# Moving the per-type adjacency block transposes from TensorE and PSUM to DMA transposes on the ScalarE queue

A Trainium2 kernel in raw Bass, reviewed for correctness before it was run.

## The reference

~~~python
import numpy as np
import jax
import jax.numpy as jnp
def _softmax(x, axis=-1):
    return jax.nn.softmax(x, axis=axis)
def _gelu(x):
    return jax.nn.gelu(x, approximate=True)
def _silu(x):
    return jax.nn.silu(x)
def _sigmoid(x):
    return jax.nn.sigmoid(x)
def _layernorm(x, axis=-1, eps=1e-05):
    m = jnp.mean(x, axis=axis, keepdims=True)
    v = jnp.var(x, axis=axis, keepdims=True)
    return (x - m) / jnp.sqrt(v + eps)
def _scatter_add(tgt, idx, src, axis=0):
    return tgt.at[idx].add(src)
def _segment_sum(src, seg, n):
    return jax.ops.segment_sum(src, seg, n)
kernel_name = 'mk_gnn_resnorm_d4_gnn_r8_da2587'
def setup_inputs(seed: int=0):
    np.random.seed(seed)
    _w = jnp.asarray
    def _rec_inputs():
        import jax
        import jax.numpy as jnp
        _gk = jax.random.key(seed)
        x = -0.0001538 + 1 * jax.random.normal(jax.random.fold_in(_gk, 1), (1536, 512), jnp.float32)
        _s = jax.random.randint(jax.random.fold_in(_gk, 2), (12288,), 0, 1536, jnp.int32)
        _d = jax.random.randint(jax.random.fold_in(_gk, 3), (12288,), 0, 1536, jnp.int32)
        _loop = jnp.arange(1536, dtype=jnp.int32)
        src = jnp.concatenate([_s, _d, _loop])
        dst = jnp.concatenate([_d, _s, _loop])
        _o = jnp.argsort(dst, stable=True)
        src = src[_o]
        dst = dst[_o]
        edge_type_2 = jax.random.randint(jax.random.fold_in(_gk, 14), (26112,), 0, 2, jnp.int32)
        edge_weight = jax.random.uniform(jax.random.fold_in(_gk, 15), (26112,), jnp.float32, 0.0, 0.999998)
        return (x, src, dst, edge_type_2, edge_weight)
    x, src, dst, edge_type_2, edge_weight = _rec_inputs()
    def _L0_gnn_setup():
        import jax, jax.numpy as jnp
        import numpy as np
        N = 1536
        B = 64
        R = 36
        E = 24576
        D_IN = 512
        D_OUT = 512
        P = 256
        D_IMG = 1024
        key = jax.random.key(seed)
        ks = jax.random.split(key, 12)
        def w(k, shape, fan_in):
            return jax.random.normal(k, shape, dtype=jnp.float32) / np.float32(np.sqrt(fan_in))
        return {'h': jax.random.normal(ks[0], (N, D_IN), dtype=jnp.float32), 'img_feats': jax.random.normal(ks[1], (B, R, D_IMG), dtype=jnp.float32), 'batch_ids': jax.random.randint(ks[2], (N,), 0, B, dtype=jnp.int32), 'src': jax.random.randint(ks[3], (E,), 0, N, dtype=jnp.int32), 'dst': jax.random.randint(ks[4], (E,), 0, N, dtype=jnp.int32), 'Wf': w(ks[5], (D_IN, P), D_IN), 'bf': jnp.zeros((P,), jnp.float32), 'Wi': w(ks[6], (D_IMG, P), D_IMG), 'bi': jnp.zeros((P,), jnp.float32), 'Wa': w(ks[7], (P, 1), P), 'ba': jnp.zeros((1,), jnp.float32), 'Wn': w(ks[8], (D_IN, D_OUT), D_IN), 'bn': jnp.zeros((D_OUT,), jnp.float32), 'Wim': w(ks[9], (D_IMG, D_OUT), D_IMG), 'bim': jnp.zeros((D_OUT,), jnp.float32), 'Wap': w(ks[10], (2 * D_OUT, D_OUT), 2 * D_OUT), 'bap': jnp.zeros((D_OUT,), jnp.float32)}
    _L0_gnn_all = _L0_gnn_setup()
    _L0_gnn_in = {k: v for k, v in _L0_gnn_all.items() if k in ('img_feats', 'Wf', 'bf', 'Wi', 'bi', 'Wa', 'ba', 'Wn', 'bn', 'Wim', 'bim', 'Wap', 'bap')}
    del _L0_gnn_all
    def _L1_gnn_setup():
        import jax, jax.numpy as jnp
        import numpy as np
        NUM_RELATIONS = 2
        NUM_BASES = 30
        HIDDEN = 512
        N_NODES = 1250
        N_EDGES = 20000
        def rgcn_gate_layer(x, row, col, edge_type, basis, att, gate_w, root, bias):
            H = x.shape[1]
            w = jnp.einsum('rb,bio->rio', att, basis)
            x_j = x[col]
            msgs = []
            for r in range(NUM_RELATIONS):
                gate = jax.nn.sigmoid(x_j @ gate_w[r, :, 0])
                msgs.append(gate[:, None] * x_j @ w[r])
            msg = jnp.where((edge_type == 0)[:, None], msgs[0], msgs[1])
            agg = jax.ops.segment_sum(msg, row, num_segments=x.shape[0])
            return agg + x @ root + bias
        key = jax.random.key(seed)
        ks = jax.random.split(key, 16)
        H, R, B = (HIDDEN, NUM_RELATIONS, NUM_BASES)
        bound = 1.0 / np.sqrt(B * H)
        u = lambda k, shape: jax.random.uniform(k, shape, jnp.float32, -bound, bound)
        inp = {'x': jax.random.normal(ks[0], (N_NODES, H), jnp.float32), 'edge_index': jax.random.randint(ks[1], (2, N_EDGES), 0, N_NODES, jnp.int32), 'edge_type': jax.random.randint(ks[2], (N_EDGES,), 0, R, jnp.int32), 'basis1': u(ks[3], (B, H, H)), 'att1': u(ks[4], (R, B)), 'gate_w1': u(ks[5], (R, H, 1)), 'root1': u(ks[6], (H, H)), 'bias1': u(ks[7], (H,)), 'basis2': u(ks[8], (B, H, H)), 'att2': u(ks[9], (R, B)), 'gate_w2': u(ks[10], (R, H, 1)), 'root2': u(ks[11], (H, H)), 'bias2': u(ks[12], (H,))}
        return inp
    _L1_gnn_all = _L1_gnn_setup()
    _L1_gnn_in = {k: v for k, v in _L1_gnn_all.items() if k in ('basis1', 'att1', 'gate_w1', 'root1', 'bias1', 'basis2', 'att2', 'gate_w2', 'root2', 'bias2')}
    del _L1_gnn_all
    def _L2_gnn_setup():
        import jax, jax.numpy as jnp
        import numpy as np
        N, E, F, H, L = (1250, 20000, 512, 512, 5)
        def _gin_layer(h, src, dst, W, b, e, num_nodes):
            agg = jax.ops.segment_sum(h[src], dst, num_segments=num_nodes)
            z = (1.0 + e) * h + agg
            return jax.nn.relu(z @ W + b)
        key = jax.random.key(seed)
        ks = jax.random.split(key, 6)
        x = jax.random.normal(ks[0], (N, F), dtype=jnp.float32)
        edge_index = jax.random.randint(ks[1], (2, E), 0, N, dtype=jnp.int64)
        W1 = jax.random.normal(ks[2], (F, H), dtype=jnp.float32) * (1.0 / np.sqrt(F))
        b1 = jnp.zeros((H,), dtype=jnp.float32)
        Ws = jax.random.normal(ks[3], (L - 1, H, H), dtype=jnp.float32) * (1.0 / np.sqrt(H))
        bs = jnp.zeros((L - 1, H), dtype=jnp.float32)
        eps = jnp.zeros((L,), dtype=jnp.float32)
        return {'x': x, 'edge_index': edge_index, 'W1': W1, 'b1': b1, 'Ws': Ws, 'bs': bs, 'eps': eps}
    _L2_gnn_all = _L2_gnn_setup()
    _L2_gnn_in = {k: v for k, v in _L2_gnn_all.items() if k in ('W1', 'b1', 'Ws', 'bs', 'eps')}
    del _L2_gnn_all
    def _L3_gnn_setup():
        import jax, jax.numpy as jnp
        import numpy as np
        N_NODES = 6250
        key = jax.random.key(seed)
        k1, k2, k3, k4, k5 = jax.random.split(key, 5)
        N, E, DIN, DOUT = (N_NODES, 200000, 512, 512)
        x = jax.random.normal(k1, (N, DIN), dtype=jnp.float32)
        weight = jax.random.normal(k2, (DIN, DOUT), dtype=jnp.float32) * (1.0 / np.sqrt(DIN))
        bias = jax.random.normal(k3, (DOUT,), dtype=jnp.float32) * 0.02
        edge_index = jax.random.randint(k4, (2, E), 0, N, dtype=jnp.int64)
        edge_vals = jax.random.uniform(k5, (E,), dtype=jnp.float32)
        return {'x': x, 'weight': weight, 'bias': bias, 'edge_index': edge_index, 'edge_vals': edge_vals}
    _L3_gnn_all = _L3_gnn_setup()
    _L3_gnn_in = {k: v for k, v in _L3_gnn_all.items() if k in ('weight', 'bias')}
    del _L3_gnn_all
    return {'x': x, 'src': src, 'dst': dst, 'edge_type_2': edge_type_2, 'edge_weight': edge_weight, 'L0_gnn_img_feats': _L0_gnn_in['img_feats'], 'L0_gnn_Wf': _L0_gnn_in['Wf'], 'L0_gnn_bf': _L0_gnn_in['bf'], 'L0_gnn_Wi': _L0_gnn_in['Wi'], 'L0_gnn_bi': _L0_gnn_in['bi'], 'L0_gnn_Wa': _L0_gnn_in['Wa'], 'L0_gnn_ba': _L0_gnn_in['ba'], 'L0_gnn_Wn': _L0_gnn_in['Wn'], 'L0_gnn_bn': _L0_gnn_in['bn'], 'L0_gnn_Wim': _L0_gnn_in['Wim'], 'L0_gnn_bim': _L0_gnn_in['bim'], 'L0_gnn_Wap': _L0_gnn_in['Wap'], 'L0_gnn_bap': _L0_gnn_in['bap'], 'L1_gnn_basis1': _L1_gnn_in['basis1'], 'L1_gnn_att1': _L1_gnn_in['att1'], 'L1_gnn_gate_w1': _L1_gnn_in['gate_w1'], 'L1_gnn_root1': _L1_gnn_in['root1'], 'L1_gnn_bias1': _L1_gnn_in['bias1'], 'L1_gnn_basis2': _L1_gnn_in['basis2'], 'L1_gnn_att2': _L1_gnn_in['att2'], 'L1_gnn_gate_w2': _L1_gnn_in['gate_w2'], 'L1_gnn_root2': _L1_gnn_in['root2'], 'L1_gnn_bias2': _L1_gnn_in['bias2'], 'L2_gnn_W1': _L2_gnn_in['W1'], 'L2_gnn_b1': _L2_gnn_in['b1'], 'L2_gnn_Ws': _L2_gnn_in['Ws'], 'L2_gnn_bs': _L2_gnn_in['bs'], 'L2_gnn_eps': _L2_gnn_in['eps'], 'L3_gnn_weight': _L3_gnn_in['weight'], 'L3_gnn_bias': _L3_gnn_in['bias']}
def reference(x, src, dst, edge_type_2, edge_weight, L0_gnn_img_feats, L0_gnn_Wf, L0_gnn_bf, L0_gnn_Wi, L0_gnn_bi, L0_gnn_Wa, L0_gnn_ba, L0_gnn_Wn, L0_gnn_bn, L0_gnn_Wim, L0_gnn_bim, L0_gnn_Wap, L0_gnn_bap, L1_gnn_basis1, L1_gnn_att1, L1_gnn_gate_w1, L1_gnn_root1, L1_gnn_bias1, L1_gnn_basis2, L1_gnn_att2, L1_gnn_gate_w2, L1_gnn_root2, L1_gnn_bias2, L2_gnn_W1, L2_gnn_b1, L2_gnn_Ws, L2_gnn_bs, L2_gnn_eps, L3_gnn_weight, L3_gnn_bias):
    import jax
    import jax.numpy as jnp
    def _L0_gnn_ref(h, img_feats, batch_ids, src, dst, Wf, bf, Wi, bi, Wa, ba, Wn, bn, Wim, bim, Wap, bap):
        import jax, jax.numpy as jnp
        import numpy as np
        N = 1536
        B = 64
        R = 36
        E = 24576
        D_IN = 512
        D_OUT = 512
        P = 256
        D_IMG = 1024
        node_proj = h @ Wf + bf
        img_proj = img_feats @ Wi + bi
        img_proj_n = img_proj[batch_ids]
        logits = (jnp.tanh(node_proj[:, None, :] + img_proj_n) @ Wa)[..., 0] + ba[0]
        att = jax.nn.softmax(logits, axis=1)
        img_n = img_feats[batch_ids]
        img = jnp.einsum('nr,nrd->nd', att, img_n)
        h1 = h @ Wn + bn
        neigh = jax.ops.segment_sum(h1[src], dst, num_segments=N)
        msg = neigh + img @ Wim + bim
        out = jax.nn.relu(jnp.concatenate([msg, h1], axis=1) @ Wap + bap)
        return out
    def _L1_gnn_ref(x, edge_index, edge_type, basis1, att1, gate_w1, root1, bias1, basis2, att2, gate_w2, root2, bias2):
        import jax, jax.numpy as jnp
        import numpy as np
        NUM_RELATIONS = 2
        NUM_BASES = 30
        HIDDEN = 512
        N_NODES = 1250
        N_EDGES = 20000
        def rgcn_gate_layer(x, row, col, edge_type, basis, att, gate_w, root, bias):
            H = x.shape[1]
            w = jnp.einsum('rb,bio->rio', att, basis)
            x_j = x[col]
            msgs = []
            for r in range(NUM_RELATIONS):
                gate = jax.nn.sigmoid(x_j @ gate_w[r, :, 0])
                msgs.append(gate[:, None] * x_j @ w[r])
            msg = jnp.where((edge_type == 0)[:, None], msgs[0], msgs[1])
            agg = jax.ops.segment_sum(msg, row, num_segments=x.shape[0])
            return agg + x @ root + bias
        row, col = (edge_index[0], edge_index[1])
        h = jax.nn.relu(rgcn_gate_layer(x, row, col, edge_type, basis1, att1, gate_w1, root1, bias1))
        out = rgcn_gate_layer(h, row, col, edge_type, basis2, att2, gate_w2, root2, bias2)
        return out
    def _L2_gnn_ref(x, edge_index, W1, b1, Ws, bs, eps):
        import jax, jax.numpy as jnp
        import numpy as np
        N, E, F, H, L = (1250, 20000, 512, 512, 5)
        def _gin_layer(h, src, dst, W, b, e, num_nodes):
            agg = jax.ops.segment_sum(h[src], dst, num_segments=num_nodes)
            z = (1.0 + e) * h + agg
            return jax.nn.relu(z @ W + b)
        src, dst = (edge_index[0], edge_index[1])
        num_nodes = x.shape[0]
        h = _gin_layer(x, src, dst, W1, b1, eps[0], num_nodes)
        for i in range(Ws.shape[0]):
            h = _gin_layer(h, src, dst, Ws[i], bs[i], eps[i + 1], num_nodes)
        return jax.nn.log_softmax(h, axis=1)
    def _L3_gnn_ref(x, weight, bias, edge_index, edge_vals):
        import jax, jax.numpy as jnp
        import numpy as np
        N_NODES = 6250
        support = x @ weight
        dst, src = (edge_index[0], edge_index[1])
        msgs = support[src] * edge_vals[:, None]
        out = jax.ops.segment_sum(msgs, dst, num_segments=x.shape[0])
        return out + bias
    edge_index = jnp.stack([src, dst])
    batch0 = jnp.zeros((1536,), jnp.int32)
    x = _layernorm(x + _L0_gnn_ref(x, L0_gnn_img_feats, batch0, src, dst, L0_gnn_Wf, L0_gnn_bf, L0_gnn_Wi, L0_gnn_bi, L0_gnn_Wa, L0_gnn_ba, L0_gnn_Wn, L0_gnn_bn, L0_gnn_Wim, L0_gnn_bim, L0_gnn_Wap, L0_gnn_bap), axis=-1)
    x = _layernorm(x + _L1_gnn_ref(x, edge_index, edge_type_2, L1_gnn_basis1, L1_gnn_att1, L1_gnn_gate_w1, L1_gnn_root1, L1_gnn_bias1, L1_gnn_basis2, L1_gnn_att2, L1_gnn_gate_w2, L1_gnn_root2, L1_gnn_bias2), axis=-1)
    x = _layernorm(x + _L2_gnn_ref(x, edge_index, L2_gnn_W1, L2_gnn_b1, L2_gnn_Ws, L2_gnn_bs, L2_gnn_eps), axis=-1)
    x = _layernorm(x + _L3_gnn_ref(x, L3_gnn_weight, L3_gnn_bias, edge_index, edge_weight), axis=-1)
    return x
_drawn_inputs = setup_inputs
def setup_inputs(seed=0):
    import zlib
    import numpy as np
    out = dict(_drawn_inputs(seed))
    spreads = {'L0_gnn_bf': (0.0, 2.0),
     'L0_gnn_bi': (0.0, 2.0),
     'L0_gnn_bn': (0.0, 0.1),
     'L0_gnn_bim': (0.0, 0.1),
     'L0_gnn_bap': (0.0, 0.1),
     'L2_gnn_b1': (0.0, 0.491),
     'L2_gnn_bs': (0.0, 2.0),
     'L2_gnn_eps': (0.0, 2.0)}
    factors = {'L0_gnn_Wf': 64.0,
     'L1_gnn_basis1': 8.0,
     'L1_gnn_att1': 8.0,
     'L1_gnn_gate_w1': 8.0,
     'L1_gnn_root1': 8.0,
     'L1_gnn_bias1': 8.0,
     'L1_gnn_basis2': 8.0,
     'L1_gnn_att2': 8.0,
     'L1_gnn_gate_w2': 8.0,
     'L1_gnn_root2': 4.991,
     'L1_gnn_bias2': 4.741,
     'L3_gnn_bias': 8.0,
     'L0_gnn_Wi': 8.0,
     'L0_gnn_Wa': 8.0}
    for name, (base, spread) in spreads.items():
        noise = np.random.default_rng([zlib.crc32(name.encode()), seed]).standard_normal(out[name].shape)
        drawn = base * np.exp(spread * noise) if base else spread * noise
        out[name] = jnp.asarray(drawn.astype(out[name].dtype))
    for name, factor in factors.items():
        out[name] = (out[name] * factor).astype(out[name].dtype)
    return out
~~~

## The kernel before

This version passed the check below.

Parts that the change does not touch are left out, as marked.

~~~python
import concourse.bass as bass
from concourse import mybir
from contextlib import ExitStack
F32, F16, BF16 = mybir.dt.float32, mybir.dt.float16, mybir.dt.bfloat16
I32 = mybir.dt.int32
ALU, ACT, AX = mybir.AluOpType, mybir.ActivationFunctionType, mybir.AxisListType
P = 128
N, D = 1536, 512
NT = N // P
E = 26112
ET = E // P
EC = ET + 4
ER = ET // 2
W = 16
NW = N // W
STEP = 3
MOST = -(-ET // STEP)
TW = W * 2 * NT
AWW = W * NT
REL = 4
RING = 3
CHUNKS_OF = {1: 8, 2: 8, 3: 4, 4: 4, 5: 4, 6: 4, 7: 4, 8: 0}
V_OF = {1: 0, 3: 1, 4: 2, 5: 3, 6: 4, 7: 5}
NORM_OF = {0: 0, 2: 1, 7: 2, 8: 3}
R_OF = {n: r for r, n in NORM_OF.items()}
BB_COUNT = {3: 3, 4: 4, 5: 4, 6: 5, 7: 5, 8: 6}
MEASURED = (0, 2, 4, 5, 6, 7)
N_SMALL = 5 + 4
LO_BY = 4096.0
RG, PJ = 36, 256
FAR = 1000.0
def tick(r, i):
    return NT * r + i + 1
def program(nc, ins, out):
    with ExitStack() as ctx:
        def sb(name, shape, dt):
            return ctx.enter_context(nc.sbuf_tensor(name, shape, dt))
        def sem(name):
            return ctx.enter_context(nc.semaphore(name))
        adj = sb("adj", [P, 3, NT, N], F16)
        hs = sb("hs", [P, 2, 2, NT, D], F16)
        xt = sb("xt", [P, NT, 4, P], F32)
        ident = sb("ident", [P, P], F32)
        ident16 = sb("ident16", [P, P], F16)
        psum = ctx.enter_context(nc.psum_tensor("psum", [P, 8, 512], F32))
        hflat = hs[:, :, :, :, :].rearrange("p a b c d -> p (a b c d)")
# ... lines 47 to 66 left out
        def part(buf, byte, shape, dt=F32):
# ... lines 68 to 71 left out
            if len(shape) == 1:
                return v
            names = "abcd"[:len(shape)]
            return v.rearrange(f"p ({' '.join(names)}) -> p {' '.join(names)}", **{k: n_ for k, n_ in zip(names, shape)})
        H1 = 2 * NT * D * 2
        wim = part(hflat, 0, [8, D])
# ... lines 78 to 85 left out
        wf = wb[:, 0, :, 0:PJ]
        adj_flat = [adj[:, m, :, :].rearrange("p j n -> p (j n)") for m in range(3)]
        logit_t = part(adj_flat[2], 0, [N])
        LOGIT = (2, 3, 7)
        tanh = part(adj_flat[2], 0, [2, 4, 512])
        LOTS = 3 * 9 * 2
# ... lines 92 to 98 left out
        def squares_of(r):
            v = ua[:, :, :] if r - 1 in NORM_OF else kits[kit_of[r - 1]]["yb"]
            return v.bitcast(BF16)[:, :, 0:D]
        sup = part(hflat, 0, [NT, D])
        aw = part(adj[:, 1:3, :, :].rearrange("p m j n -> p (m j n)"), 0, [NT, N])
        xs_dram = [nc.dram_tensor(f"x{k}_scratch", [N, D], F32, kind="Internal").ap() for k in range(3)]
        as_dram = nc.dram_tensor("as_scratch", [P, NT * N], F16, kind="Internal").ap()
        ts_dram = nc.dram_tensor("ts_scratch", [P, NT * N], F16, kind="Internal").ap()
        wc_dram = [nc.dram_tensor(f"comb{k}_scratch", [8, P, D], F32, kind="Internal").ap() for k in range(2)]
        aw_dram = nc.dram_tensor("aw_scratch", [P, NT, N], F32, kind="Internal").ap()
        flat = hs[:, :, :, :, :].rearrange("p a b c d -> p (a b c d)")
        at = 0
        def lay(n, dt, shape_str=None, **kw):
            nonlocal at
            size = n * (2 if dt in (F16, BF16) else 4) // 2
            v = flat[:, at:at + size]
            at += size
            if dt != F16:
                v = v.bitcast(dt)
            return v.rearrange(shape_str, **kw) if shape_str else v
        erow_i = lay(4 * 256, I32, "p (a e) -> p a e", a=4)
        erow = lay(4 * 256, F32, "p (a e) -> p a e", a=4)
        ecol = lay(4 * EC, F32, "p (a t) -> p a t", a=4)
        krel = lay(2 * 2 * EC, F32, "p (b a t) -> p b a t", b=2, a=2)
        iota_s = lay(REL * TW, F16)
        onehot_s = lay(STEP * P, F32, "p (k s) -> p k s", k=STEP)
        onehot_s16 = onehot_s.rearrange("p k s -> p (k s)").bitcast(BF16).rearrange("p (k s h) -> p k h s", k=STEP, h=2)[:, :, 1, :]
        onehot_t = lay(STEP * TW, F16, "p (k c) -> p k c", k=STEP)
        onehot_w = lay(STEP * AWW, F32, "p (k c) -> p k c", k=STEP)
        basis = [flat[:, 0:4 * D * 2].bitcast(F32), lay(4 * D, F32)]
        aw_stage = xt[:, :, :, :].rearrange("p a b d -> p (a b d)")[:, 0:2 * NT * P].rearrange("p (k j d) -> p k j d", k=2, j=NT)
        span = lay(2 * 2 * NW, F32, "p (f h w) -> p f h w", f=2, h=2)
        spant = lay(2 * NW, F32, "p (h w) -> p h w", h=2)
# ... lines 132 to 134 left out
        wcol = lay(8, F32)
        wrow = lay(4 * NW, F32, "p (a w) -> p a w", a=4)
        wrow_i = lay(4 * NW, I32, "p (a w) -> p a w", a=4)
        zeros = lay(P, BF16)
        rest = xt[:, :, :, :].rearrange("p a b d -> p (a b d)")[:, 2 * NT * P:]
        aw_row = rest[:, 0:N]
        erow_d = rest[:, N:N + 256]
        typed = wb[:, :, :, :].rearrange("p a b n -> p (a b n)").bitcast(F16)[:, 0:2 * 2 * NT * P].rearrange("p (k m j d) -> p k m j d", k=2, m=2, j=NT)
        assert at <= 2 * 2 * NT * D
        c_ready = sem("c_ready")
        edges_in = sem("edges_in")
        side_ps, side_out = sem("side_ps"), sem("side_out")
        erow_ready = sem("erow_ready")
        ecol_ps = sem("ecol_ps")
        keys_ready = sem("keys_ready")
        span_ready = sem("span_ready")
        spant_ps = sem("spant_ps")
        wcol_ready = sem("wcol_ready")
        wrow_ps = sem("wrow_ps")
        ranges_ready = sem("ranges_ready")
        onehot_ready = [sem(f"onehot_ready{k}") for k in range(STEP)]
        onehot_free = [sem(f"onehot_free{k}") for k in range(STEP)]
        krel_ready = sem("krel_ready")
        win_free = [sem(f"win_free{b}") for b in range(RING)]
        typed_summed = sem("typed_summed")
        row_out = sem("row_out")
        dve_done = sem("dve_done")
        built = sem("built")
        weights = {k: sem("in_" + k) for k in ("wf", "wi", "img", "wim", "small", "wn", "wt", "wbm", "ts_out", "ts_in", "root", "l1a", "l1b", "aw", "att", "as_out", "as_in")}
        gin_in = [sem(f"gin_in{k}") for k in range(6)]
        bias_in = {}
        x_in = [sem(f"x_in{k}") for k in range(NT // 3)]
        tiny = sem("tiny_ready")
        x_ps, x_cp, x_sq = sem("x_ps"), sem("x_cp"), sem("x_sq")
        proj_ps, proj_cp = sem("proj_ps"), sem("proj_cp")
        imgt_ps, imgt_cp, ip_ps, pb_ready = sem("imgt_ps"), sem("imgt_cp"), sem("ip_ps"), sem("pbias_ready")
        tanh_ready, tanh_used = sem("tanh_ready"), sem("tanh_used")
        lt_ready, ln_ps, logit_ready, exp_ready, att_ready, att_ps, att_cp = [sem(x) for x in (
            "logit_t_ready", "logit_ps", "logit_ready", "exp_ready", "att_ready", "att_ps", "att_t_ready")]
        gt_ps, gt_ready, g2_ps, g2_ready = sem("gt_ps"), sem("gt_ready"), sem("g2_ps"), sem("g2_ready")
        seen_ps, seen_read = sem("attended_ps"), sem("attended_read")
        sq_ready, sq_used, col_read = sem("sq_ready"), sem("sq_used"), sem("colnorms_read")
        r2_col, r2_all, scale_ready = sem("rownorm_col"), sem("rownorm_all"), sem("scale_ready")
        u_ps, u_hi, u_lo = sem("u_ps"), sem("u_hi"), sem("u_lo")
        h1_ready, h1t_ps, h1t_cp = sem("h1_ready"), sem("h1t_ps"), sem("h1t_cp")
        acc_ps, acc_read = sem("acc_ps"), sem("acc_read")
        m_ps, m_cp = sem("m_ps"), sem("m_cp")
        o_ps, o_read = sem("o_ps"), sem("o_read")
        relu_ready = sem("relu_ready")
        v_pre, v_ready = sem("v_pre"), sem("v_ready")
        t_ps, t_cp = sem("t_ps"), sem("t_cp")
        var_ready, std_ready = sem("var_ready"), sem("std_ready")
        y_ready, y_out = sem("y_ready"), [sem(f"y_out{k}") for k in range(2)]
        res_in = [sem(f"res_in{k}") for k in range(2)]
        gate_ps, gate_cp, gate_t = sem("gate_rows_ps"), sem("gate_rows_cp"), sem("gate_cols_ps")
        gate_sig, gate_ready = sem("gate_sig"), sem("gate_ready")
        norm_ready = sem("norm_ready")
        lsm_neg, lsm_exp = sem("lsm_negmax"), sem("lsm_lnsum")
        basis_in = [sem(f"basis_in{k}") for k in range(2)]
        comb_out = [sem(f"comb_out{k}") for k in range(2)]
        act_done = sem("act_done")
        attw_ready = sem("attw_ready")
        bb_in = [sem(f"bb_in{k}") for k in range(2)]
        fin = sem("fin")
        block = ctx.enter_context(nc.Block())
        BLOCKS = N // P
        PER = P // W
        CH = 2 * 32
        side, by_window = [], {u: [] for u in range(NW)}
        for u in range(NW):
            here = []
            s, q = u // PER - 1, u % PER
            if s >= 0 and 1 <= q <= 3:
                here += [("turn", s, 2 * (q - 1)), ("turn", s, 2 * (q - 1) + 1)]
            if u == NW - 1:
                here += [("turn", BLOCKS - 1, n) for n in range(6)]
            if u % 3 != 2:
                n = 2 * (u // 3) + u % 3
                here.append(("basis", n // (CH // 2), n % (CH // 2)))
            for what in here:
                by_window[u].append((len(side),) + what)
                side.append(what)
        lot_of = {what: n for n, what in enumerate(side)}
        def evicted(w):
            return win_free[w % RING], w // RING + 2
        def staged_again(s):
            return lot_of[("turn", s - 2, 5)] + 1
        def side_copied(n):
            return n + 3
        win = [psum[:, 2 * b:2 * b + 2, :] for b in range(RING)]
        bases = [ins[f"L1_gnn_basis{l + 1}"].rearrange("b (j i) o -> (b j) (i o)", j=4) for l in range(2)]
        combs = [wc_dram[l].rearrange("j (c q) o -> q j c o", q=4) for l in range(2)]
        FIRST_BITS, STEPS_BITS = ET.bit_length(), MOST.bit_length()
        PACKED = ((NW * MOST) << (FIRST_BITS + STEPS_BITS)) + (ET << STEPS_BITS) + MOST
        def unpack(v):
            why = "packed from values within these bounds"
            return (nc.s_assert_within((v >> STEPS_BITS) & ((1 << FIRST_BITS) - 1), 0, ET - 1, skip_runtime_bounds_check_because=why),
                    nc.s_assert_within(v & ((1 << STEPS_BITS) - 1), 1, MOST, skip_runtime_bounds_check_because=why),
                    nc.s_assert_within(v >> (FIRST_BITS + STEPS_BITS), 0, NW * MOST, skip_runtime_bounds_check_because=why))
        @block.sync
        def _(sp):
            for a, name in enumerate(("src", "dst", "edge_type_2")):
                sp.dma_start(erow_i[0:ER, a, :], ins[name].rearrange("(r e) -> r e", e=256)).then_inc(edges_in, 16)
            sp.dma_start(erow[0:ER, 3, :], ins["edge_weight"].rearrange("(r e) -> r e", e=256)).then_inc(edges_in, 16)
            for l in range(2):
                for t in range(2):
                    for j in range(4):
                        sp.dma_start(attc[j:120:4, l, t:t + 1], ins[f"L1_gnn_att{l + 1}"][t].unsqueeze(1),
                                     allow_slow_non_contiguous=True).then_inc(weights["att"], 16)
            def load_chunk(n):
                l, c = n // (CH // 2), n % (CH // 2)
# ... lines 246 to 250 left out
            for n in range(CH):
                l, c = n // (CH // 2), n % (CH // 2)
                lot = lot_of[("basis", l, c)]
                if n + 2 < CH:
                    sp.wait_ge(side_ps, lot + 1)
                    load_chunk(n + 2)
                sp.wait_ge(side_out, side_copied(lot))
                for q in range(4):
                    sp.dma_start(combs[l][q, :, c, :], ua[32 * q:32 * q + 8, n % 2, :]).then_inc(comb_out[n % 2], 16)
            sp.wait_ge(row_out, 16 * (NT + 1))
            sp.wait_ge(built, 4)
            def x_tile(src, i):
                return src[P * i:P * i + P, :]
            x3 = ins["x"].rearrange("(g k p) d -> g p k d", p=P, k=3)
            for g in range(NT // 3):
# ... lines 266 to 325 left out
            def gin_weights(l):
                r = 3 + l
                w_in = ins["L2_gnn_W1"] if l == 0 else ins["L2_gnn_Ws"][l - 1]
                sp.dma_start(wb[:, r % 2, :, :], w_in.rearrange("(k p) n -> p k n", p=P)).then_inc(gin_in[l], 16)
            def gin_bias(l):
                bias((3 + l) % 2, 2, ins["L2_gnn_b1"] if l == 0 else ins["L2_gnn_bs"][l - 1])
            norm_tiles(0, 0, ins["x"], xs_dram[0], early=first_of_l1)
            for k in range(2):
# ... lines 334 to 366 left out
        def _(pool):
            pool.memset(ident[:], 0.0).then_inc(c_ready, 1)
            pool.wait_ge(c_ready, 1)
            pool.affine_select(out=ident[:], in_=ident[:], compare_op=ALU.not_equal, fill=1.0, base=0,
                               pattern=[[-1, P]], channel_multiplier=1).then_inc(c_ready, 1)
            pool.wait_ge(c_ready, 2)
            pool.tensor_copy(ident16[:], ident[:])
            pool.memset(zeros, 0.0)
            pool.memset(ones[:], 1.0)
# ... lines 376 to 393 left out
            pool.sem_inc(row_out, 16)
            pool.sem_inc(side_out, 2)
            pool.wait_ge(keys_ready, 1)
            for a in range(2):
# ... lines 398 to 411 left out
        def _(dve):
# ... lines 413 to 481 left out
            def sum_types(s):
                for k in range(RING):
                    dve.wait_ge(*evicted(PER * s + PER - 1 - k))
                dve.tensor_tensor(adj[:, 0, :, P * s:P * s + P], typed[:, s % 2, 0, :, :], typed[:, s % 2, 1, :, :], ALU.add).then_inc(typed_summed, 1)
            following = window(0)
            for w in range(NW):
# ... lines 488 to 524 left out
            seen = [0]
            def column_max(bank, n_slots):
                seen[0] += 4 * n_slots
                dve.wait_ge(sq_used, seen[0])
                dve.tensor_reduce(scl[:, 3:4], psum[:, bank:bank + n_slots, :].rearrange("p b c -> p (b c)"), AX.X, ALU.max).then_inc(col_read, 1)
            def next_column_max(i, r):
                if i == 10 and r < 8:
# ... lines 532 to 647 left out
            for l in range(2):
                r = 1 + l
                scale(520.0 if l == 0 else None)
                dve.wait_ge(gate_sig, l + 1)
                dve.tensor_scalar(gates[:, 1, :, :], gates[:, 0, :, :], scl[:, 0:1], None, ALU.mult).then_inc(gate_ready, 1)
                dve.wait_ge(gate_ready, l + 1)
                for i in range(NT):
# ... lines 655 to 658 left out
                    x.then_inc(u_lo, 1)
                dve.wait_ge(bb_in[l], 16 * (3 if l == 0 else 2))
                for i in range(NT):
                    dve.wait_ge(o_ps, tick(r, i))
# ... lines 663 to 665 left out
                    if l == 0:
# ... lines 667 to 671 left out
                        next_column_max(i, r + 1)
                    else:
                        dve.scalar_tensor_tensor(vt[:, :], psum[:, i % 2, :], scl[:, 1:2], vt[:, :], ALU.mult, ALU.add).then_inc(acc_read, 1)
                        dve.wait_ge(acc_read, tick(r, i))
# ... lines 676 to 699 left out
            for l in range(5):
                r = 3 + l
                scale(520.0 if l == 0 else None)
                for i in range(NT):
                    dve.wait_ge(u_hi, tick(r, i))
# ... lines 705 to 729 left out
                    normed(NT - 2)
                    log_softmax_end(NT - 1)
                    normed(NT - 1)
                if l < 4:
                    dve.wait_ge(v_ready, tick(V_OF[r], NT - 1))
            dve.wait_ge(bb_in[0], 16 * BB_COUNT[8])
            for i in range(NT):
                dve.wait_ge(acc_ps, tick(8, i))
                dve.tensor_tensor(vt[:, :], psum[:, i % 2, :], kit["bb"][:, 0, :], ALU.add).then_inc(acc_read, 1)
                dve.wait_ge(acc_read, tick(8, i))
                t = 3 * NT + i
                dve.wait_ge(res_in[i % 2], 16 * (t // 2 + 1))
                step(dve.tensor_tensor(vt[:, :], vt[:, :], kit["xin"][:, i % 2, :], ALU.add))
                layernorm(3, i, 2, vt[:, :])
        @block.scalar
        def _(act):
            act.wait_ge(ranges_ready, 1)
            def side_lot(n, kind, a, q):
                bank = psum[:, 6 + n % 2, :]
                act.wait_ge(side_ps, n + 1)
                if kind == "basis":
                    c = a * (CH // 2) + q
                    act.wait_ge(comb_out[c % 2], 64 * (c // 2 + 1))
                    act.activation(ua[:, c % 2, :], bank, ACT.Copy).then_inc(side_out, 1)
                elif q == 1:
                    for t in range(2):
                        x = act.activation(adj[:, 1 + t, a, (1 - t) * 1024:(1 - t) * 1024 + 512],
                                           bank.bitcast(F16)[:, t * 512:t * 512 + 512], ACT.Copy)
                    x.then_inc(side_out, 1)
                elif q < 3:
                    act.activation(adj[:, 1 + q // 2, a, q // 2 * 512:q // 2 * 512 + 1024],
                                   bank.bitcast(F16), ACT.Copy).then_inc(side_out, 1)
                else:
                    if q == 3:
                        act.wait_ge(row_out, 16 * (a + 1))
                    act.activation(aw_row[:, 512 * (q - 3):512 * (q - 2)], bank, ACT.Copy).then_inc(side_out, 1)
                    if q == 5:
                        act.wait_ge(side_out, side_copied(n))
                        act.dma_start(aw_dram[:, a, :], aw_row).then_inc(row_out, 16)
            def move_keys(n):
                act.wait_ge(krel_ready, n)
                for a, by in ((0, REL * TW), (1, REL * AWW)):
                    x = act.activation(krel[:, n % 2, a, :], krel[:, (n - 1) % 2, a, :], ACT.Copy, bias=float(-by))
                x.then_inc(krel_ready, 1)
            following = act.value_load(wrow_i[0:1, 2, 0:1], min_val=1, max_val=NW * MOST)
            for w in range(NW):
                s, u, b = w // PER, w % PER, w % RING
                through = following
                if w + 1 < NW:
                    following = act.value_load(wrow_i[0:1, 2, w + 1:w + 2], min_val=1, max_val=NW * MOST)
                if u == 0 and s >= 2:
                    act.wait_ge(side_ps, staged_again(s))
                    act.wait_ge(typed_summed, s - 1)
                act.wait_ge(onehot_free[STEP - 1], through + 1)
                act.activation(typed[:, s % 2, :, :, W * u:W * u + W],
                               win[b][:, 0, 0:TW].rearrange("p (d m j) -> p m j d", d=W, m=2), ACT.Copy)
                act.activation(aw_stage[:, s % 2, :, W * u:W * u + W],
                               win[b][:, 1, 0:AWW].rearrange("p (d j) -> p j d", d=W), ACT.Copy).then_inc(win_free[b], 1)
                if w % REL == REL - 1 and w // REL + 2 < NW // REL:
                    move_keys(w // REL + 2)
                for lot in by_window[w]:
                    side_lot(*lot)
            act.drain().then_inc(built, 1)
            n_act = [0]
            def step(ins_):
                n_act[0] += 1
                ins_.then_inc(act_done, 1)
                act.wait_ge(act_done, n_act[0])
            act.wait_ge(built, 4)
            for k in range(2):
                act.wait_ge(comb_out[k], 64 * 33)
            for i in range(NT):
                act.wait_ge(x_in[i // 3], 16)
                if i == 3:
                    act.dma_start(img[0:RG, :], ins["L0_gnn_img_feats"][0]).then_inc(weights["img"], 16)
                    act.dma_start(wi, ins["L0_gnn_Wi"].rearrange("(k p) n -> p k n", p=P)).then_inc(weights["wi"], 16)
                if i == 9:
                    act.dma_start(wb[:, 1, :, :], ins["L0_gnn_Wn"].rearrange("(k p) n -> p k n", p=P)).then_inc(weights["wn"], 16)
                    act.dma_start(wim, ins["L0_gnn_Wim"].rearrange("(k p) n -> p k n", p=P)).then_inc(weights["wim"], 16)
                if i >= 2:
                    act.wait_ge(x_sq, i - 1)
                act.activation(ua[:, i % 2, :], x_first[:, i % 9, :], ACT.Square, accum_out=norm2[:, i:i + 1]).then_inc(x_sq, 1)
            seen = [0]
            def colnorms(slot, chunks, squares):
                for c in chunks:
                    seen[0] += 1
                    if seen[0] > 2:
                        act.wait_ge(sq_used, seen[0] - 2)
                    act.activation(squares[:, c % 2, :], wb[:, slot + c // 4, c % 4, :], ACT.Square).then_inc(sq_ready, 1)
            def next_colnorms(r, i):
                c = 2 * (i - 5)
                if 0 <= c < CHUNKS_OF[r]:
                    if c == 0:
                        act.wait_ge(weights["l1" + "ab"[r - 1]] if r < 3 else gin_in[r - 3], 32 if r < 3 else 16)
                    colnorms(0 if r < 3 else r % 2, (c, c + 1), squares_of(r))
            act.wait_ge(weights["wn"], 16)
            act.wait_ge(x_sq, NT)
# ... lines 827 to 839 left out
            for i in range(NT + 1):
# ... lines 841 to 849 left out
                act.wait_ge(t_ps, tick(0, j))
                act.activation(xt[:, j, :, :].rearrange("p k n -> p (k n)"), psum[:, 7, :], ACT.Copy).then_inc(t_cp, 1)
                next_colnorms(1, j)
            def transposed(r, i):
                act.wait_ge(t_ps, tick(r, i))
                act.activation(xt[:, i, :, :].rearrange("p k n -> p (k n)"), psum[:, 7, :], ACT.Copy).then_inc(t_cp, 1)
                next_colnorms(r + 1, i)
            def std(n, i):
                act.wait_ge(var_ready, tick(n, i))
                act.activation(lnst[:, i % 2, 8:9], lnst[:, i % 2, 7:8], ACT.Sqrt, bias=bcol[:, 5:6]).then_inc(std_ready, 1)
            def relu(r, i):
                if r == 1:
                    act.wait_ge(acc_read, tick(r, i))
                else:
                    act.wait_ge(v_pre, tick(V_OF[r] - 1, i))
                act.activation(ua[:, i % 2, :], ua[:, i % 2, :], ACT.Relu).then_inc(relu_ready, 1)
# ... lines 866 to 868 left out
            for l in range(2):
                r = 1 + l
                act.wait_ge(gate_ps, l + 1)
                act.activation(vt[0:96, :], psum[0:96, 6, :], ACT.Copy).then_inc(gate_cp, 1)
                act.wait_ge(gate_t, l + 1)
                if l:
# ... lines 875 to 878 left out
                for i in range(NT):
                    act.wait_ge(u_ps, tick(r, i))
                    for t in range(2):
                        x = act.activation(hs[:, t, 0, i, :], psum[:, 2 + 2 * (i % 2) + t, :], ACT.Copy, scale=gates[:, 1, i, t:t + 1])
                    x.then_inc(u_hi, 1)
                for i in range(NT + 1):
                    if l == 0:
                        if i < NT:
                            relu(r, i)
                    elif i < NT:
                        std(1, i)
                    if i:
                        transposed(r, i - 1)
            for l in range(5):
                r = 3 + l
                act.wait_ge(scale_ready, 4 + l)
                for i in range(NT):
                    act.wait_ge(u_ps, tick(r, i))
                    act.activation(hs[:, 0, 0, i, :], psum[:, 2 + i % 2, :], ACT.Copy, scale=scl[:, 0:1]).then_inc(u_hi, 1)
                for i in range(NT + 1):
                    if i < NT:
                        if l < 4:
                            relu(r, i)
                        else:
                            act.wait_ge(lsm_neg, i + 1)
                            step(act.activation(kits[2]["mt"][:, i % 2, :, :].rearrange("p k n -> p (k n)"), ua[:, i % 2, :], ACT.Exp,
# ... lines 905 to 917 left out
            for i in range(NT):
                act.wait_ge(u_ps, tick(8, i))
                act.activation(sup[:, i, :], psum[:, 2 + i % 2, :], ACT.Copy).then_inc(u_hi, 1)
            for i in range(NT):
                std(3, i)
        @block.tensor
        def _(pe):
# ... lines 925 to 927 left out
            for a in range(4):
                for h in range(2):
                    c = 256 * (a % 2) + ER * h
                    x = pe.transpose(psum[:, a // 2, c:c + ER], erow[0:ER, a, P * h:P * h + P], ident[0:ER, 0:ER])
            x.then_inc(ecol_ps, 1)
            pe.wait_ge(span_ready, 4)
            for f in range(2):
                for h in range(2):
                    x = pe.transpose(psum[0:NW, 2 + f, ER * h:ER * h + ER], span[0:ER, f, h, :], ident[0:ER, 0:ER])
            x.then_inc(spant_ps, 1)
            pe.wait_ge(wcol_ready, 1)
            for f in range(2):
                x = pe.matmul(psum[0:1, 4, NW * f:NW * f + NW], wcol[0:NW, 2 + f:3 + f], ident[0:NW, 0:NW], start=True, stop=True)
            x.then_inc(wrow_ps, 1)
            pe.wait_ge(ranges_ready, 1)
            pe.wait_ge(attw_ready, 2)
            def side_lot(n, kind, a, q):
                bank = psum[:, 6 + n % 2, :]
                pe.wait_ge(side_out, side_copied(n - 2))
                if kind == "basis":
                    c = a * (CH // 2) + q
                    pe.wait_ge(basis_in[c % 2], 16 * (c // 2 + 1))
                    for v in range(4):
                        x = pe.matmul(bank[32 * v:32 * v + 32, :], attw[0:120, a, :], basis[c % 2][0:120, D * v:D * v + D], start=True, stop=True)
                else:
                    if q == 0:
                        for k in range(RING):
                            pe.wait_ge(*evicted(PER * a + PER - 1 - k))
                    if q < 3:
                        for m in range(8):
                            t, j = divmod(8 * q + m, NT)
                            x = pe.transpose(bank.bitcast(F16)[:, P * m:P * m + P], typed[:, a % 2, t, j, :], ident16[:])
                    else:
                        for m in range(4):
                            x = pe.transpose(bank[:, P * m:P * m + P], aw_stage[:, a % 2, 4 * (q - 3) + m, :], ident[:])
                x.then_inc(side_ps, 1)
            def window(w):
                return pe.value_load(wrow_i[0:1, 0, w:w + 1], min_val=0, max_val=PACKED)
            following = window(0)
            for w in range(NW):
                b = w % RING
                _, steps, before = unpack(following)
                if w + 1 < NW:
                    following = window(w + 1)
                pe.wait_ge(win_free[b], w // RING + 1)
                for c in range(2):
                    pe.matmul(win[b][:, c, 0:2], zeros, zeros[:, 0:2], start=True, stop=True, skip_group_check=True)
                with pe.Fori(0, steps) as q:
                    for k in range(STEP):
                        pe.wait_ge(onehot_ready[k], before + q + 1)
                        pe.matmul(win[b][:, 0, 0:TW], onehot_s16[:, k, :], onehot_t[:, k, :], start=False, stop=True, skip_group_check=True)
                        x = pe.matmul(win[b][:, 1, 0:AWW], onehot_s[:, k, :], onehot_w[:, k, :], start=False, stop=True, skip_group_check=True)
                        x.then_inc(onehot_free[k], 1)
                for lot in by_window[w]:
                    side_lot(*lot)
            pe.drain().then_inc(built, 1)
            pe.wait_ge(built, 4)
            def x_turned(tiles):
                for i in tiles:
# ... lines 987 to 989 left out
                    for k in range(4):
                        x = pe.transpose(psum[:, 6 + i % 2, P * k:P * k + P], x_first[:, i % 9, P * k:P * k + P], ident[:])
                    x.then_inc(x_ps, 1)
            x_turned(range(9))
            pe.wait_ge(weights["img"], 16)
            for k in range(8):
                x = pe.transpose(psum[:, 4, RG * k:RG * k + RG], img[0:RG, P * k:P * k + P], ident[0:RG, 0:RG])
            x.then_inc(imgt_ps, 1)
            pe.wait_ge(imgt_cp, 1)
# ... lines 999 to 1013 left out
            seen = [0]
            def colnorms(bank, chunks, squares):
                for c in chunks:
                    seen[0] += 1
                    pe.wait_ge(sq_ready, seen[0])
                    pe.matmul(psum[:, bank + c // 4, :], ones[:], squares[:, c % 2, :], start=c % 4 == 0, stop=c % 4 == 3).then_inc(sq_used, 1)
            def rows(bank, i, w, first=True, last=True):
                for k in range(4):
                    x = pe.matmul(psum[:, bank, :], xt[:, i, k, :], w[:, k, :], start=first and k == 0, stop=last and k == 3)
                return x
            def aggregate(r, i, mats, between=None):
                n = 0
                for t, m in enumerate(mats):
                    for j in range(NT):
# ... lines 1028 to 1030 left out
                        for half in range(2):
                            n += 1
                            own = r in range(3, 8)
                            x = pe.matmul(psum[:, i % 2 + (4 * half if own else 0), :], adj[:, m, j, P * i:P * i + P], hs[:, t, half, j, :],
                                          start=n == 1 or (own and n == 2), stop=n == 2 * NT * len(mats) or (own and n == 2 * NT - 1))
                        if n == 2 * NT * len(mats):
# ... lines 1037 to 1039 left out
            def back(i):
                for k in range(4):
                    x = pe.transpose(psum[:, 7, P * k:P * k + P], src_t(i)[:, P * k:P * k + P], ident[:])
                return x
            def next_colnorms(r, i):
                c = 2 * (i - 6)
                if 0 <= c < CHUNKS_OF[r]:
                    colnorms(2, (c, c + 1), squares_of(r))
            def all_gates(l):
# ... lines 1049 to 1054 left out
                for q in range(4):
                    x = pe.transpose(psum[:, 7, 96 * q:96 * q + 96], vt[0:96, P * q:P * q + P], ident[0:96, 0:96])
                x.then_inc(gate_t, 1)
            def u_tile(r, i):
# ... lines 1059 to 1064 left out
                if r in (1, 2):
# ... lines 1066 to 1071 left out
                    rows(b + 1, i, wb[:, 1, :, :]).then_inc(u_ps, 1)
                else:
                    if i == 0:
                        pe.wait_ge(gin_in[r - 3], 16)
                    if i >= 2:
                        pe.wait_ge(u_lo if r < 8 else u_hi, tick(r, i - 2))
                    rows(2 + i % 2, i, wb[:, r % 2, :, :]).then_inc(u_ps, 1)
            n_dots = [0]
            def dots(count):
                for _ in range(count):
                    n = n_dots[0]
                    if n == LOTS:
                        return
                    n_dots[0] += 1
                    c, a, h = n // 18, n // 2 % 9, n % 2
# ... lines 1087 to 1099 left out
            for i in range(NT + 1):
# ... lines 1101 to 1105 left out
                if i > 0:
# ... lines 1107 to 1109 left out
                    for k in range(4):
                        x = pe.transpose(psum[:, 6, P * k:P * k + P], ua[:, (i - 1) % 2, P * k:P * k + P], ident[:])
                    x.then_inc(h1t_ps, 1)
            pe.wait_ge(weights["wt"], 16)
# ... lines 1114 to 1119 left out
            for i in range(NT + 1):
# ... lines 1121 to 1124 left out
                if i:
# ... lines 1126 to 1129 left out
                    for k in range(4):
                        x = pe.transpose(psum[:, 6, P * k:P * k + P], ua[:, j % 2, P * k:P * k + P], ident[:])
                    x.then_inc(m_ps, 1)
                    dots(1)
# ... lines 1134 to 1142 left out
            for i in range(NT):
                x = pe.transpose(psum[:, 2 + i // 4, P * (i % 4):P * (i % 4) + P], logit_t[:, P * i:P * i + P], ident[:])
            x.then_inc(ln_ps, 1)
            pe.wait_ge(att_ready, 1)
            for q in range(3):
                for k in range(4):
                    x = pe.transpose(psum[0:RG, 4 + q, P * k:P * k + P], att[:, 4 * q + k, :], ident[:])
                x.then_inc(att_ps, 1)
            def attended(j):
# ... lines 1152 to 1157 left out
            for j in range(NT):
# ... lines 1159 to 1166 left out
                for k in range(4):
                    x = pe.transpose(psum[:, 7, P * k:P * k + P], kits[0]["yb"][:, j % 2, P * k:P * k + P], ident[:])
                x.then_inc(t_ps, 1)
                next_colnorms(1, j)
            def finish(r, i, src, ready):
                if i == NT - 1:
                    u_tile(r + 1, 0)
                    if r >= 2:
                        u_tile(r + 1, 1)
                pe.wait_ge(ready, tick(V_OF[r] if ready is relu_ready else NORM_OF[r], i))
                if i:
                    pe.wait_ge(t_cp, tick(r, i - 1))
# ... lines 1179 to 1225 left out
def kernel(**inputs):
# ... lines 1227 to 1231 left out
    for name, a in inputs.items():
        a = np.ascontiguousarray(a)
        arrays[f"in_{name}"] = a
        aps[name] = nc.dram_tensor(f"in_{name}", a.shape, mybir.dt.from_np(a.dtype), kind="ExternalInput").ap()
    out = nc.dram_tensor("out", [N, D], F32, kind="ExternalOutput").ap()
# ... lines 1237 to 1240 left out
~~~

## The change

The adjacency build stages one 128-row block of two edge-type count matrices in fp16 and must transpose twelve 128×128 pieces per type into `adj`. This change replaces the PE transposes through PSUM banks 6 and 7, and their ScalarE copies, with two SBUF-to-SBUF DMA transposes per block issued by ScalarE. Each block's side lots drop from six to three, keeping only the fp32 `aw_stage` transposes. A new semaphore, `typed_turned`, counts the transposes, so that the double-buffered `typed` staging is refilled, and `built` is raised, only after they land.

~~~diff
--- before.py
+++ after.py
@@ -155,9 +155,9 @@
         onehot_ready = [sem(f"onehot_ready{k}") for k in range(STEP)]
         onehot_free = [sem(f"onehot_free{k}") for k in range(STEP)]
         krel_ready = sem("krel_ready")
         win_free = [sem(f"win_free{b}") for b in range(RING)]
-        typed_summed = sem("typed_summed")
+        typed_summed, typed_turned = sem("typed_summed"), sem("typed_turned")
         row_out = sem("row_out")
         dve_done = sem("dve_done")
         built = sem("built")
         weights = {k: sem("in_" + k) for k in ("wf", "wi", "img", "wim", "small", "wn", "wt", "wbm", "ts_out", "ts_in", "root", "l1a", "l1b", "aw", "att", "as_out", "as_in")}
@@ -204,11 +204,11 @@
         for u in range(NW):
             here = []
             s, q = u // PER - 1, u % PER
             if s >= 0 and 1 <= q <= 3:
-                here += [("turn", s, 2 * (q - 1)), ("turn", s, 2 * (q - 1) + 1)]
+                here += [("turn", s, q - 1)]
             if u == NW - 1:
-                here += [("turn", BLOCKS - 1, n) for n in range(6)]
+                here += [("turn", BLOCKS - 1, n) for n in range(3)]
             if u % 3 != 2:
                 n = 2 * (u // 3) + u % 3
                 here.append(("basis", n // (CH // 2), n % (CH // 2)))
             for what in here:
@@ -217,9 +217,9 @@
         lot_of = {what: n for n, what in enumerate(side)}
         def evicted(w):
             return win_free[w % RING], w // RING + 2
         def staged_again(s):
-            return lot_of[("turn", s - 2, 5)] + 1
+            return lot_of[("turn", s - 2, 2)] + 1
         def side_copied(n):
             return n + 3
         win = [psum[:, 2 * b:2 * b + 2, :] for b in range(RING)]
         bases = [ins[f"L1_gnn_basis{l + 1}"].rearrange("b (j i) o -> (b j) (i o)", j=4) for l in range(2)]
@@ -750,23 +750,20 @@
                 if kind == "basis":
                     c = a * (CH // 2) + q
                     act.wait_ge(comb_out[c % 2], 64 * (c // 2 + 1))
                     act.activation(ua[:, c % 2, :], bank, ACT.Copy).then_inc(side_out, 1)
-                elif q == 1:
-                    for t in range(2):
-                        x = act.activation(adj[:, 1 + t, a, (1 - t) * 1024:(1 - t) * 1024 + 512],
-                                           bank.bitcast(F16)[:, t * 512:t * 512 + 512], ACT.Copy)
-                    x.then_inc(side_out, 1)
-                elif q < 3:
-                    act.activation(adj[:, 1 + q // 2, a, q // 2 * 512:q // 2 * 512 + 1024],
-                                   bank.bitcast(F16), ACT.Copy).then_inc(side_out, 1)
                 else:
-                    if q == 3:
+                    if q == 0:
                         act.wait_ge(row_out, 16 * (a + 1))
-                    act.activation(aw_row[:, 512 * (q - 3):512 * (q - 2)], bank, ACT.Copy).then_inc(side_out, 1)
-                    if q == 5:
+                    act.activation(aw_row[:, 512 * q:512 * (q + 1)], bank, ACT.Copy).then_inc(side_out, 1)
+                    if q == 2:
                         act.wait_ge(side_out, side_copied(n))
                         act.dma_start(aw_dram[:, a, :], aw_row).then_inc(row_out, 16)
+            def turn_types(s):
+                act.wait_ge(*evicted(PER * s + PER - 1))
+                for t in range(2):
+                    act.dma_start_transpose(adj[:, 1 + t, s, :].rearrange("p (j n) -> p j n", j=NT),
+                                            typed[:, s % 2, t, :, :].rearrange("p j n -> p (j n)")).then_inc(typed_turned, 16)
             def move_keys(n):
                 act.wait_ge(krel_ready, n)
                 for a, by in ((0, REL * TW), (1, REL * AWW)):
                     x = act.activation(krel[:, n % 2, a, :], krel[:, (n - 1) % 2, a, :], ACT.Copy, bias=float(-by))
@@ -778,18 +775,22 @@
                 if w + 1 < NW:
                     following = act.value_load(wrow_i[0:1, 2, w + 1:w + 2], min_val=1, max_val=NW * MOST)
                 if u == 0 and s >= 2:
                     act.wait_ge(side_ps, staged_again(s))
+                    act.wait_ge(typed_turned, 32 * (s - 1))
                     act.wait_ge(typed_summed, s - 1)
                 act.wait_ge(onehot_free[STEP - 1], through + 1)
                 act.activation(typed[:, s % 2, :, :, W * u:W * u + W],
                                win[b][:, 0, 0:TW].rearrange("p (d m j) -> p m j d", d=W, m=2), ACT.Copy)
                 act.activation(aw_stage[:, s % 2, :, W * u:W * u + W],
                                win[b][:, 1, 0:AWW].rearrange("p (d j) -> p j d", d=W), ACT.Copy).then_inc(win_free[b], 1)
                 if w % REL == REL - 1 and w // REL + 2 < NW // REL:
                     move_keys(w // REL + 2)
+                if u == PER - 1:
+                    turn_types(s)
                 for lot in by_window[w]:
                     side_lot(*lot)
+            act.wait_ge(typed_turned, 32 * BLOCKS)
             act.drain().then_inc(built, 1)
             n_act = [0]
             def step(ins_):
                 n_act[0] += 1
@@ -952,15 +953,10 @@
                 else:
                     if q == 0:
                         for k in range(RING):
                             pe.wait_ge(*evicted(PER * a + PER - 1 - k))
-                    if q < 3:
-                        for m in range(8):
-                            t, j = divmod(8 * q + m, NT)
-                            x = pe.transpose(bank.bitcast(F16)[:, P * m:P * m + P], typed[:, a % 2, t, j, :], ident16[:])
-                    else:
-                        for m in range(4):
-                            x = pe.transpose(bank[:, P * m:P * m + P], aw_stage[:, a % 2, 4 * (q - 3) + m, :], ident[:])
+                    for m in range(4):
+                        x = pe.transpose(bank[:, P * m:P * m + P], aw_stage[:, a % 2, 4 * q + m, :], ident[:])
                 x.then_inc(side_ps, 1)
             def window(w):
                 return pe.value_load(wrow_i[0:1, 0, w:w + 1], min_val=0, max_val=PACKED)
             following = window(0)
~~~

## The check

The check is the build for the chip, then a run in the instruction-level simulator with its race detector on. The run must end, and the outputs must be finite and agree with the reference within bounds. The ways it can end:

A. it passes
B. a data race: two accesses to the same memory (SBUF, PSUM or DRAM) that nothing orders, a PSUM bank conflict among them
C. a semaphore race: a wait that different increments can meet, or an increment or clear that is not ordered with a wait and can change what the wait sees
D. deadlock or hang: instructions wait on each other for ever, whether the build finds the cycle, the simulator stops, or the run times out
E. NaN or inf turns up in an output or on the way
F. wrong values: finite, but they differ from the reference by more than the check allows
G. a read of memory that was never written or still holds another tile's data, or an access out of bounds
H. the build refuses the kernel: no space, an operand or instruction that the hardware rules do not allow, or a check of the builder such as low-precision accumulation
I. the chip stops the program with an error

## The review, before the run

**Layout.** The old PE path gave `adj[p, 1+t, a, 128*j+n] = typed[n, a%2, t, j, p]`, split over q = 0, 1, 2. The new call reads `typed[:, s % 2, t]` flattened to [128, 1536] and writes `adj[:, 1 + t, s, :]` viewed as [128, 12, 128]. With the usual blocked meaning, `out[p, j, n] = in[n, 128*j+p]`, the result is identical. The dtype is 2-byte, there are 128 partitions, and offsets within the tensors are multiples of 32 bytes. The queue is ScalarE's, which is HWDGE. No other transposing stream appears in the shown code. What remains is whether the builder accepts this 3-D SBUF-to-SBUF form.

**Lot counts.** Turns are now 12 × 3 = 36 and basis lots are 64, so there are 100 lots. Each raises `side_ps` and `side_out` once. `lot_of[("turn", s - 2, 2)]` exists and names the last lot that reads `aw_stage`. `side_copied` still matches the initial 2. The `aw_row` slices 0..2 cover 1536 columns, and `row_out` is unchanged. The last window carries three turns for block 11. No cycle was found: `turn_types` waits only on ScalarE's own eviction and runs before the side lots.

**Writes to `typed` before the DMA reads it.** `act.wait_ge(*evicted(PER * s + PER - 1))` waits for the last eviction of the block. Earlier evictions are earlier ScalarE instructions. The passing version already lets one increment cover an earlier activation: the `typed` copy has none, and the `aw_stage` copy after it has one. All 128 columns are written by eight windows of 16. Safe.

**`adj` after the DMA.** `act.wait_ge(typed_turned, 32 * BLOCKS)` comes before the drain that raises `built`. It needs all 24 × 16 = 384 increments, so it is exact. Before `built`, DVE writes only `adj[:, 0]`, which is disjoint.

**DVE's read of `typed`.** `act.wait_ge(typed_summed, s - 1)` still orders it against reuse.

**Reuse of `typed` after the DMA.** This place deserves the least trust. At `u == 0 and s >= 2`, ScalarE runs `act.wait_ge(typed_turned, 32 * (s - 1))`, meant to say that blocks 0..s-2 have been transposed. One window earlier, at `u == PER - 1` of block s-1, it already issued block s-1's two transposes on the same semaphore.

Take s = 2. Block 0's pair was issued at w = 7 and block 1's pair at w = 15. Nothing waits on `typed_turned` between them, because s = 1 fails the `s >= 2` condition. At w = 16 up to 64 increments are outstanding and the wait asks for 32. A mix from both blocks can meet it while block 0's DMA still reads `typed[:, 0]`. The next activation then overwrites that half.

The same holds for every later s. The previous wait, at w = 8(s-1), asked only for 32(s-2), so blocks s-2 and s-1 may both be in flight.

One issuing queue does not repair this. The Trainium skill's DMA page says completion is not FIFO per issuing engine, and that two in-flight DMAs sharing one semaphore let the later one's early increments fill the earlier one's count. The surrounding code avoids the pattern: `comb_out[c % 2]`, `basis_in[c % 2]`, `res_in[i % 2]` and `y_out` are split by parity, and `row_out` is waited to its full issued count before the next DMA. `typed_turned` is neither split nor fully waited.

In simulated time block 0's transposes probably finish long before w = 16, so values would come out right. A detector that judges order rather than timing should object at the wait, before it reaches the overwrite. If it judges only memory accesses, the same hole appears as a race on `typed`.

**Numerics.** The same fp16 values are moved without arithmetic, so there is no change.

Chances: A 17%, B 10%, C 61%, D 2%, E 0%, F 3%, G 1%, H 6%, I 0%.

Forecast: C

## The result

The version failed with a semaphore race.

~~~text
SemaphoreRace: Activation (I-14779) waits for semaphore $123 typed_turned >= 32, which can be met by Activation (I-14618) (incremented it to 16), Activation (I-14619) (incremented it to 32) and also by Activation (I-14763) (incremented it to 48), Activation (I-14764) (incremented it to 64): on hardware the wait may pass after either.
~~~

## The repair

A later version passed the same check. Against the failing version:

~~~diff
--- before.py
+++ after.py
@@ -150,19 +150,19 @@
         span_ready = sem("span_ready")
         spant_ps = sem("spant_ps")
         wcol_ready = sem("wcol_ready")
         wrow_ps = sem("wrow_ps")
         ranges_ready = sem("ranges_ready")
         onehot_ready = [sem(f"onehot_ready{k}") for k in range(STEP)]
         onehot_free = [sem(f"onehot_free{k}") for k in range(STEP)]
         krel_ready = sem("krel_ready")
         win_free = [sem(f"win_free{b}") for b in range(RING)]
-        typed_summed, typed_turned = sem("typed_summed"), sem("typed_turned")
+        typed_summed, typed_turned = sem("typed_summed"), [sem(f"typed_turned{k}") for k in range(2)]
         row_out = sem("row_out")
         dve_done = sem("dve_done")
         built = sem("built")
         weights = {k: sem("in_" + k) for k in ("wf", "wi", "img", "wim", "small", "wn", "wt", "wbm", "ts_out", "ts_in", "root", "l1a", "l1b", "aw", "att", "as_out", "as_in")}
         gin_in = [sem(f"gin_in{k}") for k in range(6)]
         bias_in = {}
         x_in = [sem(f"x_in{k}") for k in range(NT // 3)]
         tiny = sem("tiny_ready")
         x_ps, x_cp, x_sq = sem("x_ps"), sem("x_cp"), sem("x_sq")
@@ -756,46 +756,47 @@
                         act.wait_ge(row_out, 16 * (a + 1))
                     act.activation(aw_row[:, 512 * q:512 * (q + 1)], bank, ACT.Copy).then_inc(side_out, 1)
                     if q == 2:
                         act.wait_ge(side_out, side_copied(n))
                         act.dma_start(aw_dram[:, a, :], aw_row).then_inc(row_out, 16)
             def turn_types(s):
                 act.wait_ge(*evicted(PER * s + PER - 1))
                 for t in range(2):
                     act.dma_start_transpose(adj[:, 1 + t, s, :].rearrange("p (j n) -> p j n", j=NT),
-                                            typed[:, s % 2, t, :, :].rearrange("p j n -> p (j n)")).then_inc(typed_turned, 16)
+                                            typed[:, s % 2, t, :, :].rearrange("p j n -> p (j n)")).then_inc(typed_turned[s % 2], 16)
             def move_keys(n):
                 act.wait_ge(krel_ready, n)
                 for a, by in ((0, REL * TW), (1, REL * AWW)):
                     x = act.activation(krel[:, n % 2, a, :], krel[:, (n - 1) % 2, a, :], ACT.Copy, bias=float(-by))
                 x.then_inc(krel_ready, 1)
             following = act.value_load(wrow_i[0:1, 2, 0:1], min_val=1, max_val=NW * MOST)
             for w in range(NW):
                 s, u, b = w // PER, w % PER, w % RING
                 through = following
                 if w + 1 < NW:
                     following = act.value_load(wrow_i[0:1, 2, w + 1:w + 2], min_val=1, max_val=NW * MOST)
                 if u == 0 and s >= 2:
                     act.wait_ge(side_ps, staged_again(s))
-                    act.wait_ge(typed_turned, 32 * (s - 1))
+                    act.wait_ge(typed_turned[s % 2], 32 * (s // 2))
                     act.wait_ge(typed_summed, s - 1)
                 act.wait_ge(onehot_free[STEP - 1], through + 1)
                 act.activation(typed[:, s % 2, :, :, W * u:W * u + W],
                                win[b][:, 0, 0:TW].rearrange("p (d m j) -> p m j d", d=W, m=2), ACT.Copy)
                 act.activation(aw_stage[:, s % 2, :, W * u:W * u + W],
                                win[b][:, 1, 0:AWW].rearrange("p (d j) -> p j d", d=W), ACT.Copy).then_inc(win_free[b], 1)
                 if w % REL == REL - 1 and w // REL + 2 < NW // REL:
                     move_keys(w // REL + 2)
                 if u == PER - 1:
                     turn_types(s)
                 for lot in by_window[w]:
                     side_lot(*lot)
-            act.wait_ge(typed_turned, 32 * BLOCKS)
+            for k in range(2):
+                act.wait_ge(typed_turned[k], 16 * BLOCKS)
             act.drain().then_inc(built, 1)
             n_act = [0]
             def step(ins_):
                 n_act[0] += 1
                 ins_.then_inc(act_done, 1)
                 act.wait_ge(act_done, n_act[0])
             act.wait_ge(built, 4)
             for k in range(2):
                 act.wait_ge(comb_out[k], 64 * 33)
~~~

## Why

**The fault.** One semaphore, `typed_turned`, counts the transposes of both halves of `typed`. The wait that guards the reuse of one half asks for less than has already been issued on it.

`turn_types(s)` runs at `u == PER - 1`. It issues two transposes, each with `.then_inc(typed_turned, 16)`, so each block adds 32. With `PER` = 8, block 0's pair is issued in window 7 and block 1's pair in window 15.

The first wait on the semaphore comes in window 16, where s = 2: `act.wait_ge(typed_turned, 32 * (s - 1))`, which asks for 32. The guard `u == 0 and s >= 2` gives no wait in window 8. All this is ScalarE's own program order, so 64 increments have been issued when the wait asks for 32, and nothing has confirmed that the first 32 arrived.

The message reports exactly this. Of the waits on `typed_turned`, only the s = 2 wait asks for 32. I-14618 and I-14619 take the count to 16 and 32, and are block 0's pair. I-14763 and I-14764 take it to 48 and 64, and are block 1's pair. The four increments are unordered completions of DMAs, so reaching 32 does not say which pair has finished.

By the same arithmetic every later wait up to s = 11 asks for 32(s − 1) when 32s have been issued. The tool names only the first.

The `side_ps` wait placed before the refill does not help. `act.wait_ge(side_ps, staged_again(s))` used to follow PE's reads of both `typed` and `aw_stage`. After the change the PE turn lots read `aw_stage` and no longer `typed`, and the `typed_summed` wait covers DVE's read, so `typed_turned` alone covers the DMA's reads of `typed`.

**The repair.** `typed_turned` becomes two semaphores. The increment goes to `typed_turned[s % 2]`, and the wait becomes `act.wait_ge(typed_turned[s % 2], 32 * (s // 2))`.

Before block s, exactly s // 2 blocks of its parity have been turned, so the wait asks for everything issued on that semaphore. For s = 2 that is 32 of 32 on semaphore 0. For s = 3 it is 32 of 32 on semaphore 1. For s = 4 it is 64 of 64 on semaphore 0. Block s adds its own 32 only in window 8s + 7, after that wait in the same instruction stream. No other increment can stand in for the ones wanted.

The final loop, `act.wait_ge(typed_turned[k], 16 * BLOCKS)`, is the same rule at the end. Each parity has six blocks, 6 × 32 = 192 = 16 × 12. It follows from the split; the single final wait for 384 was already exact.

This cures the fault and does not merely silence the check. The refill of `typed[:, s % 2]` now truly follows both transposes of block s − 2, while block s − 1 may still be in flight. The transpose calls, their views, `turn_types`' eviction wait and the lot renumbering are unchanged in the version that passed, so none of them was a fault for this check.

Waiting for 32 * s on the single semaphore would also ask for all that was issued, at the price of waiting for block s − 1 as well. That is not run.

**Not settled.** The run shows no value damaged by the early wait, and does not show whether block 0's transposes were still in flight in simulated time.

## On a chip

It could do harm: the Trainium skill's page "DMA: Bandwidth & Descriptors" reports, measured on trn2 in another program, that two in-flight DMAs sharing one semaphore let the later one's early completions fill the earlier one's count. Here the wait could then pass while block 0's transpose still reads `typed[:, 0]`, and the next activation would overwrite it, leaving wrong counts in `adj`. Eight windows separate the two issues, so it may be rare; this kernel's behaviour on a chip was not run.

## The review in hindsight

The review was right, and named the wait that the tool named. The deciding step was to compare issued increments with the awaited value: "At w = 16 up to 64 increments are outstanding and the wait asks for 32." It got there by placing the two `turn_types` calls at w = 7 and w = 15, and by noticing that s = 1 skips the wait because of `s >= 2`.

It also refused to let the single issuing queue count as an order, and contrasted the semaphore with neighbours split by parity, such as `comb_out[c % 2]`. That is the form the repair took. It separated the semaphore race from the memory race on `typed` correctly, expecting the objection at the wait before any overwrite.

The layout and the lot counts, in which it found no fault, are consistent with the later version passing with the same transposes and lots. The final wait that it called exact did ask for all 384 increments issued.

## What to carry to other kernels

When a buffer's reader moves from an engine to a DMA, list every increment that can already have been issued on the DMA's semaphore by the time the wait is met, and compare that total with the awaited value. If the wait asks for less than the total, and no earlier wait has established that the increments it means have arrived, a later DMA's increments can meet it. With two buffers in flight, use one semaphore per buffer and wait for all that was issued on it. Issuing both DMAs from one queue does not order their completions.
